# A change to a kernel

A Trainium2 kernel in raw Bass. Each change is traced through the code before it is run; then its result is given, and at the end why.

## The inputs

From the reference program:

~~~python
kernel_name = 'mk_seq_preln_d2_jaxref_r8_9f8cfd'
~~~

The reference program's inputs, by name, type and shape:

~~~text
L0_attn_x: float32 [4, 512, 256]
L0_attn_q_kernel: float32 [16, 256, 128]
L0_attn_kv_kernel: float32 [2, 8, 256, 128]
L0_attn_out_kernel: float32 [16, 128, 256]
L0_attn_q_norm_scale: float32 [128]
L0_attn_k_norm_scale: float32 [128]
L0_ffn_gate_w: float32 [16, 256]
L0_ffn_w1: float32 [16, 352, 256]
L0_ffn_w2: float32 [16, 256, 176]
L0_ffn_shared_w1: float32 [704, 256]
L0_ffn_shared_w2: float32 [256, 352]
L1_attn_Wq: float32 [256, 256]
L1_attn_Wk: float32 [256, 256]
L1_attn_Wv: float32 [256, 256]
L1_attn_Wo: float32 [256, 256]
L1_attn_bo: float32 [256]
L1_ffn_w1: float32 [1024, 256]
L1_ffn_b1: float32 [1024]
L1_ffn_w2: float32 [256, 1024]
L1_ffn_b2: float32 [256]
~~~

## The kernel

This version passes the check below. Parts that the changes do not touch are left out, as marked.

~~~python
from contextlib import ExitStack
import concourse.bass as bass
from concourse import mybir
F32 = mybir.dt.float32
F32R = mybir.dt.float32r
BF16 = mybir.dt.bfloat16
ALU = mybir.AluOpType
ACT = mybir.ActivationFunctionType
AX = mybir.AxisListType
P = 128
BATCHES, SEQ, D = 4, 512, 256
TT = SEQ // P
KT = D // P
NTILES = BATCHES * TT
LN_EPS = 1e-5
HEADS0, KV0, HD0 = 16, 8, 128
RMS_EPS = 1e-6
ATTN_SCALE0 = 0.08838834764831845
GROUPS = KV0
STEPS = GROUPS * TT
RAW_RING, QK_RING, PROB_RING = 9, 4, 3
LAST_LAG = 8
EXPERTS, INTER, TOP_K, SHARED = 16, 176, 6, 352
FEATS = EXPERTS * INTER + SHARED
FT = -(-FEATS // P)
PIECE = 32
HEADS1, HD1 = 16, 16
PAIRS = HEADS1 // 2
C_CHUNKS = PAIRS // 2 + 1
C_CHUNK = 2 * 2 * KT * P
VW = 32
MAX_ROW = 48
SCALE1 = 0.25
DFF = 1024
HT = DFF // P
H_RING = 3
ROUTE, ROUTED = 22, 16
SG_RING = 3
QUANT_EPS = 1e-8
def build(nc, dram, out):
    with ExitStack() as ctx:
        def sem(name):
            return ctx.enter_context(nc.semaphore(name))
        def sb(name, shape, dt=F32, where=None):
            return (where or ctx).enter_context(nc.sbuf_tensor(name, shape, dt))
        ps = ctx.enter_context(nc.psum_tensor("ps", [P, 8, 512], F32))
        x_res = sb("x_res", [P, NTILES, D])
# ... lines 48 to 56 left out
        ident = sb("ident", [P, P])
# ... lines 58 to 120 left out
        bo1 = sb("bo1", [P, D], where=part_c)
# ... lines 122 to 133 left out
        oT1 = sb("oT1", [P, 2, SEQ], where=part_c)
        oinv = sb("oinv", [P, 2, TT, 4], where=part_c)
        otok = sb("otok", [P, TT, D], where=part_c)
        oTn = sb("oTn", [P, KT, SEQ], where=part_c)
# ... lines 138 to 199 left out
        m_turned, qsm_ready = sem("m_turned"), sem("qsm_ready")
        st_ready, p1_ready = sem("st_ready"), sem("p1_ready")
        o1_ready, oT1_kept, o1_turned = sem("o1_ready"), sem("oT1_kept"), sem("o1_turned")
        o1_inv, o1_normed = sem("o1_inv"), sem("o1_normed")
        on_turned, oTn_ready, out1_ready = sem("on_turned"), sem("oTn_ready"), sem("out1_ready")
        out1_summed, out1_added = sem("out1_summed"), sem("out1_added")
        quant_step, wabs_summed, quantized = sem("quant_step"), sem("wabs_summed"), sem("quantized")
        h_ready, h_act, h_high, h_split, h_used = (
            sem("h_ready"), sem("h_act"), sem("h_high"), sem("h_split"), sem("h_used"))
        block = ctx.enter_context(nc.Block())
        def wait(eng, s, value):
            if not (isinstance(value, int) and value <= 0):
                eng.wait_ge(s, value)
        HEADS_AT = {34: (0, 1), 35: (2,), 36: (3, 4), 37: (5,), 38: (6, 7), 39: (8,)}
        OLD_HEADS_AT = {0: (9, 10), 1: (11, 12), 2: (13,), 3: (14,), 4: (15,)}
        EARLY_TURNS = 3
        OLD_STEPS = 8
        def heads_next(n, new, old):
            if n == STEPS + LAST_LAG - 1:
                return (OLD_HEADS_AT[0], 0) if new else ((), 0)
            if n + 1 in HEADS_AT:
                return (HEADS_AT[n + 1], 0) if new else ((), 0)
            return (OLD_HEADS_AT.get(n + 1, ()), -1) if old else ((), 0)
# ... lines 223 to 225 left out
        def slot_age(j):
            age = 1
            while sg_slot(j - age) != sg_slot(j):
                age += 1
            return age
        C_ORDER = (0, C_CHUNKS - 1, *range(1, C_CHUNKS - 1))
        C_SPLIT_AT = {0: C_ORDER[1:3], 1: C_ORDER[3:]}
# ... lines 233 to 236 left out
        def _(sp):
            sp.dma_start(ident[:], dram["c_ident"]).then_inc(consts_loaded, 16)
            sp.dma_start(x_res[:, 0:TT, :], dram["x"][0].rearrange("(t p) d -> p t d", p=P)).then_inc(x_loaded, 16)
            for i in range(GROUPS):
                sp.dma_start(wqkv_in[:, i], dram["wqkv"][:, i]).then_inc(wqkv_loaded[i], 16)
# ... lines 242 to 263 left out
            for name, dst in (("wo1", wo1), ("c_vones", vones)):
                sp.dma_start(dst[:], dram[name]).then_inc(c_rest_loaded, 16)
            sp.dma_start(bo1[:], dram["bo1"].unsqueeze(0).to_broadcast((P, D))).then_inc(c_rest_loaded, 16)
            for name, dst in (("wm1", wm1), ("wm2", wm2), ("b1m", b1m), ("b2m", b2m)):
                sp.dma_start(dst[:], dram[name]).then_inc(wd_loaded, 16)
            for b in range(BATCHES):
                sp.wait_ge(y_added, (BATCHES + b + 1) * TT)
                sp.dma_start(out[b].rearrange("(t p) d -> p t d", p=P),
                             x_res[:, b * TT:(b + 1) * TT, :]).then_inc(out_stored, 16)
            sp.wait_ge(out_stored, 16 * BATCHES)
        @block.gpsimd
        def _(pool):
# ... lines 276 to 280 left out
            def rstd(i):
                pool.wait_ge(ln_var, i + 1)
                nc.gpsimd.tensor_tensor(ln_rs[:], ln_ve[:], minus_half[:, 0:TT], ALU.pow).then_inc(ln_rstd, 1)
            rstd(0)
            def attention_step(b, n, new, old):
                heads, back = heads_next(n, new, old)
                def split_weights(h):
                    pool.wait_ge(wo0_high, (b + back) * HEADS0 + h + 1)
                    nc.gpsimd.tensor_tensor(wo_parts[1][:, h % 2, :], wo0[:, h, :], wo_parts[0][:, h % 2, :],
                                            ALU.subtract).then_inc(wo0_split, 1)
# ... lines 291 to 294 left out
                if new and n < STEPS:
                    k, s = b * STEPS + n, n % 2
                    pool.wait_ge(summed, k + 1)
                    if n >= 2:
                        pool.wait_ge(qk_normed, k - 1)
                    nc.gpsimd.tensor_tensor(msq[:, s, :], ssum[:, s, :], eps_sum[:], ALU.add).then_inc(meaned, 1)
                    pool.wait_ge(meaned, k + 1)
                    nc.gpsimd.tensor_tensor(rms[:, s, :], msq[:, s, :], minus_half[:, 0:3],
                                            ALU.pow).then_inc(rms_ready, 1)
                    pool.wait_ge(roped, k + 1)
                    nc.gpsimd.tensor_tensor(rope1[:, s, :], rope1[:, s, :], rope2[:, s, :],
                                            ALU.add).then_inc(rotated, 1)
                for h in heads[1:2]:
                    split_weights(h)
# ... lines 309 to 320 left out
        def _(dve):
            V = nc.vector
            def x_tile(b, t):
                return x_res[:, bass.ds(b * TT + t, 1), :].rearrange("p a d -> p (a d)")
            def norm_stats(i, b):
                for t in range(TT):
                    V.bn_stats(bn_st[:, t, :], x_tile(b, t)).then_inc(ln_stats, 1)
                dve.wait_ge(ln_stats, i * TT + TT)
                V.memset(spare[:, 0:1], 0.0)
                for t in range(TT):
                    V.bn_aggr(bn_mv[:, t, :], bn_st[:, t, :]).then_inc(ln_aggr, 1)
                dve.wait_ge(ln_aggr, i * TT + TT)
                V.tensor_scalar(ln_ve[:], bn_mv[:, :, 1], LN_EPS, None, ALU.add).then_inc(ln_var, 1)
            def norm_apply(i, b):
                dve.wait_ge(ln_rstd, i + 1)
                dve.wait_ge(xn_turned, i * KT + 1)
                for t in range(TT):
                    V.tensor_scalar(xn[:, t, :], x_tile(b, t), bn_mv[:, t, 0:1], ln_rs[:, t:t + 1],
                                    ALU.subtract, ALU.mult).then_inc(xn_ready, 1)
            def split_xnT(i):
                for c in range(KT):
                    dve.wait_ge(xnT_high, i * KT + c + 1)
                    V.tensor_tensor(xnT[1][:, c, :], ps[:, c, :], xnT[0][:, c, :], ALU.subtract
                                    ).then_inc(xnT_ready, 1)
# ... lines 345 to 349 left out
            def split_wqkv(g):
                dve.wait_ge(wqkv_high, g + 1)
                V.tensor_tensor(*(w[:, g].rearrange("p c f -> p (c f)") for w in (wqkv[1], wqkv_in, wqkv[0])),
                                ALU.subtract).then_inc(wqkv_split, 1)
# ... lines 354 to 367 left out
            def attention_step(b, n, new, old):
                heads, back = heads_next(n, new, old)
                def split_head(h):
                    dve.wait_ge(enc_high, (b + back) * HEADS0 + h + 1)
                    V.tensor_tensor(enc_parts[1][h % 2][:], encT[:, h, :], enc_parts[0][h % 2][:],
                                    ALU.subtract).then_inc(enc_split, 1)
# ... lines 374 to 427 left out
                if old and n in (6, 7):
                    half = n - 6
                    dve.wait_ge(out0_ready, b * 2 - 1 + half)
                    for t in (2 * half, 2 * half + 1):
                        V.tensor_tensor(x_tile(b - 1, t), ps[:, 6 + half, (t % 2) * D:(t % 2 + 1) * D],
                                        x_tile(b - 1, t), ALU.add).then_inc(out0_added, 1)
                    if n == 7:
                        dve.wait_ge(out0_added, b * TT)
# ... lines 436 to 454 left out
                def link(ins, wait_now=True):
                    links[0] += 1
                    ins.then_inc(route_step, 1)
                    if wait_now:
                        dve.wait_ge(route_step, b * ROUTE + (4 + links[0]))
# ... lines 460 to 488 left out
            def add_half(b, half):
                dve.wait_ge(y_turned, b * 2 + half + 1)
                for t in (2 * half, 2 * half + 1):
                    V.tensor_tensor(x_tile(b, t), ps[:, 7, (t % 2) * D:(t % 2 + 1) * D], x_tile(b, t),
                                    ALU.add).then_inc(y_added, 1)
            def expert_step(b, j, new, old):
                if new and isinstance(b, int) and j + 2 < FT:
# ... lines 496 to 500 left out
                def gated():
                    dve.wait_ge(silu_ready, b * FT + j + 1)
                    s = sg_slot(j)
                    V.tensor_tensor(sg[:, s, :], ps[:, 2 + j % 2, :], sg[:, s, :], ALU.mult).then_inc(gated_ready, 1)
# ... lines 505 to 507 left out
                if m is not None and (new if m >= 0 else old):
# ... lines 509 to 517 left out
                    V.tensor_tensor(moe_act[1][:, m % FT % 2, :], sg[:, s, :], moe_act[0][:, m % FT % 2, :],
                                    ALU.subtract).then_inc(act_ready, 1)
                elif old and j == 2:
                    add_half(b - 1, 0)
                if new and j == 0:
# ... lines 523 to 529 left out
            def split_moe(j):
                dve.wait_ge(moe_high, j + 1)
                V.tensor_tensor(w1moe[1][:, j], w1_in[:, j % 2], w1moe[0][:, j], ALU.subtract)
                V.tensor_tensor(w2moe[1][:, j, :], w2_in[:, j % 2, :], w2moe[0][:, j, :], ALU.subtract
                                ).then_inc(moe_split, 1)
# ... lines 535 to 548 left out
            def split_chunk(q):
                dve.wait_ge(wc_high, C_ORDER.index(q) + 1)
                V.tensor_tensor(wc[1][:, q, :], wc_in[:, q, :], wc[0][:, q, :], ALU.subtract).then_inc(wc_split, 1)
            split_chunk(C_ORDER[0])
            def pair_step(b, n, new, old):
                kb, kq, i_next = b * PAIRS, b * (PAIRS // 2), b + 2 * BATCHES + 1
                valid = lambda m: new if m >= 0 else old
                for i in range(2 * TT):
                    if valid(n - 1):
                        m = n - 1
                        h, t = i // TT, i % TT
                        dve.wait_ge(s1_ready, (kb + m) * 2 * TT + i + 1)
                        col = 64 * h + MAX_ROW
                        V.tensor_reduce(nm1[:, m % 2, t, col:col + 1], ps[:, 2 + i % 2, :], AX.X, ALU.max,
                                        negate=True).then_inc(s1_max, 1)
                    if i == 0 and valid(n - 2):
                        m = n - 2
                        k = kb + m
                        dve.wait_ge(m_turned, k + 1)
                        if old or m >= 2:
                            dve.wait_ge(st_ready, (k - 1) * 2 * TT)
                        V.tensor_tensor(qsm[:, m % 2, :], ps[:, 7, :], qst[:, m % 2, :], ALU.add
                                        ).then_inc(qsm_ready, 1)
                    if i == 5 and new:
                        k = kb + n
                        dve.wait_ge(qk1_hi, 2 * (k + 1))
                        if old or n >= 2:
                            dve.wait_ge(qsm_ready, k - 1)
                        V.scalar_tensor_tensor(qst[:, n % 2, :], qhi[:, n % 2, :], stack[:, 0:1], ps[:, 0, :],
                                               ALU.mult, ALU.add).then_inc(qk1_stacked, 1)
                        if old or n >= 4:
                            dve.wait_ge(st_ready, (k - 3) * 2 * TT)
                        V.scalar_tensor_tensor(kst[:, n % 4, :], khi[:, n % 2, :], stack[:, 1:2], ps[:, 1, :],
                                               ALU.mult, ALU.add).then_inc(qk1_stacked, 1)
                    if i == 5 and n % 2 == 1 and valid((n - 5) // 2):
                        u = (n - 5) // 2
                        c0 = (u % (PAIRS // 2)) * 4 * HD1
                        if u == 0 and old:
                            dve.wait_ge(on_turned, KT * b)
                        dve.wait_ge(o1_turned, kq + u + 1)
                        o4 = ps[:, 6, :].rearrange("p (t h c) -> p t h c", t=TT, h=4)
                        V.reciprocal(oinv[:, u % 2, :, :], o4[:, :, :, HD1]).then_inc(o1_inv, 1)
                        dve.wait_ge(o1_inv, kq + u + 1)
                        V.tensor_tensor(otok[:, :, c0:c0 + 4 * HD1].rearrange("p t (h c) -> p t h c", h=4),
                                        o4[:, :, :, 0:HD1], oinv[:, u % 2, :, :].unsqueeze(3).to_broadcast((P, TT, 4, HD1)),
                                        ALU.mult).then_inc(o1_normed, 1)
                if new and n in (2, 3):
                    for t in (2 * n - 4, 2 * n - 3):
                        dve.wait_ge(v_ready, b * TT + t + 1)
                        V.tensor_tensor(v1[:, t, :], ps[:, t % 2, :], vones[:], ALU.add).then_inc(v_kept, 1)
                if new and n == 4:
                    norm_stats(i_next, (b + 1) % BATCHES)
                if new and n == 6:
                    norm_apply(i_next, (b + 1) % BATCHES)
                if old and n == 5:
                    for half in range(2):
                        xs = x_res[:, bass.ds((b - 1) * TT + 2 * half, 2), :]
                        dve.wait_ge(out1_ready, 2 * b - 1 + half)
                        V.tensor_tensor(xs, ps[:, 7 - half, :].rearrange("p (t d) -> p t d", t=2), xs, ALU.add
                                        ).then_inc(out1_summed, 1)
                        dve.wait_ge(out1_summed, 2 * b - 1 + half)
                        V.tensor_tensor(xs, xs, bo1[:].unsqueeze(1).to_broadcast((P, 2, D)), ALU.add
                                        ).then_inc(out1_added, 1)
                if new and n == PAIRS - 1:
                    split_xnT(i_next)
            flat = [w[:].rearrange("p a f -> p (a f)") for w in (wm1, wm2)]
            tern = [w[:].rearrange("p a f -> p (a f)") for w in (wt1, wt2)]
            def ternary_scales():
                dve.wait_ge(wabs_summed, 1)
                V.tensor_scalar(wscl[:], ps[:, 0, 0:2], 1.0 / (DFF * D), QUANT_EPS, ALU.mult, ALU.max
                                ).then_inc(quant_step, 1)
                dve.wait_ge(quant_step, 4)
                V.tensor_scalar(whalf[:], wscl[:], 0.5, None, ALU.mult).then_inc(quant_step, 1)
                V.tensor_scalar(wmhalf[:], wscl[:], -0.5, None, ALU.mult).then_inc(quant_step, 1)
                dve.wait_ge(quant_step, 6)
            def ternary_weights(i):
                V.tensor_scalar(wneg[:, i, :], flat[i], wmhalf[:, i:i + 1], None, ALU.is_lt).then_inc(quant_step, 1)
                dve.wait_ge(quant_step, 7 + i)
                V.scalar_tensor_tensor(tern[i], flat[i], whalf[:, i:i + 1], wneg[:, i, :], ALU.is_gt, ALU.subtract
                                       ).then_inc(quantized, 1)
            V.memset(ones[:], 1.0).then_inc(quant_step, 1)
            for n in range(PAIRS):
                if n == 0:
                    dve.wait_ge(c_rest_loaded, 4 * 16)
                pair_step(0, n, True, False)
                for q in C_SPLIT_AT.get(n, ()):
                    split_chunk(q)
                if n >= PAIRS - 2:
                    i = n - (PAIRS - 2)
                    dve.wait_ge(wd_loaded, 4 * 16)
                    V.tensor_reduce(wabs[:, i:i + 1], flat[i], AX.X, ALU.add, apply_absolute_value=True
                                    ).then_inc(quant_step, 1)
            with dve.Fori(1, BATCHES) as b:
                for n in range(PAIRS):
                    pair_step(b, n, True, True)
            for n in range(6):
                pair_step(BATCHES, n, False, True)
                if n == 0:
                    ternary_scales()
                if n < 4 and n >= 2:
                    ternary_weights(n - 2)
            dve.wait_ge(out1_added, 2 * BATCHES)
            def mlp_step(b, f, new, old, following):
                i_next = b + 3 * BATCHES + 1
                if following and f == 2:
                    norm_stats(i_next, b + 1)
                if following and f == 4:
                    norm_apply(i_next, b + 1)
                m = hidden_split(f)
                if m is not None and (new if m >= 0 else old):
                    k, s = b * HT + m, m % HT % H_RING
                    dve.wait_ge(h_high, k + 1)
                    V.tensor_tensor(hact2[1][:, s, :], hact[:, s, :], hact2[0][:, s, :], ALU.subtract
                                    ).then_inc(h_split, 1)
                if following and f == HT:
                    split_xnT(i_next)
                if old and f in (2, 3):
                    half, i = f - 2, b + BATCHES - 1
                    dve.wait_ge(y_turned, i * 2 + half + 1)
                    for t in (2 * half, 2 * half + 1):
                        V.tensor_tensor(x_tile(b - 1, t), ps[:, 4 + half, (t % 2) * D:(t % 2 + 1) * D],
                                        x_tile(b - 1, t), ALU.add).then_inc(y_added, 1)
            for f in range(HT + 1):
                mlp_step(0, f, True, False, True)
# ... lines 673 to 680 left out
        def _(act):
            A = nc.scalar.activation
            def keep_xnT(i):
                for c in range(KT):
                    act.wait_ge(xn_turned, i * KT + c + 2)
                    A(xnT[0][:, c, :], ps[:, c, :], ACT.Copy).then_inc(xnT_high, 1)
            keep_xnT(0)
            def split_wqkv(g):
                act.wait_ge(wqkv_loaded[g], 16)
                A(*(w[:, g].rearrange("p c f -> p (c f)") for w in (wqkv[0], wqkv_in)), ACT.Copy
                  ).then_inc(wqkv_high, 1)
            split_wqkv(0)
            def attention_step(b, n, new, old):
                k0 = b * STEPS
                heads, back = heads_next(n, new, old)
                def split_head(h):
                    act.wait_ge(enc_ready, (b + back) * STEPS + (h // 2 + 1) * TT)
                    if h >= 2:
                        act.wait_ge(head_used, (b + back) * HEADS0 + h - 1)
                    A(enc_parts[0][h % 2][:], encT[:, h, :], ACT.Copy).then_inc(enc_high, 1)
                    A(wo_parts[0][:, h % 2, :], wo0[:, h, :], ACT.Copy).then_inc(wo0_high, 1)
                if new and 7 <= n < STEPS + 7:
                    m = n - 7
# ... lines 704 to 707 left out
                    kt = slice(1, 4, 2) if m % TT == 0 else slice(0, 4)
                    A(probT[:, s, kt, :], ps[:, 5, :].rearrange("p (a f) -> p a f", a=4)[:, kt, :], ACT.Copy
                      ).then_inc(probT_ready, 1)
                if new and n == STEPS + 1:
# ... lines 712 to 714 left out
                if new and n < STEPS:
                    k, s = k0 + n, n % 2
                    act.wait_ge(projected, k + 1)
                    A(raw[:, n % RAW_RING, :], ps[:, s, :], ACT.Copy).then_inc(raw_kept, 1)
                    if n >= 2:
                        act.wait_ge(rotated, k - 1)
                    A(sq[:, s, :], ps[:, s, 0:3 * P], ACT.Square).then_inc(squared, 1)
                if new and n >= 8:
# ... lines 723 to 725 left out
                    A(encT[:, 2 * g:2 * g + 2, t * P:(t + 1) * P],
                      ps[:, 6, 0:2 * P].rearrange("p (h f) -> p h f", h=2), ACT.Copy).then_inc(enc_ready, 1)
                if new and 4 <= n < STEPS + 4:
                    m = n - 4
# ... lines 730 to 739 left out
                if new and 2 <= n < STEPS + 2:
                    m = n - 2
                    act.wait_ge(qk_turned, k0 + m + 1)
                    A(qkT[:, m % QK_RING, :, :], ps[:, 5 if m < EARLY_TURNS else 2, 0:3 * P].rearrange("p (h f) -> p h f", h=3), ACT.Copy
                      ).then_inc(qkT_ready, 1)
                for h in heads[1:2]:
                    split_head(h)
                if old and n == 4:
                    act.wait_ge(out0_summed, b)
                    A(yT[:, 0, :], ps[:, 2, :], ACT.Copy).then_inc(out0_kept, 1)
                    act.wait_ge(head_used, b * HEADS0)
                    A(yT[:, 1, :], ps[:, 7, :], ACT.Copy).then_inc(out0_kept, 1)
            for n in range(STEPS + LAST_LAG):
                if n == LAST_LAG:
# ... lines 754 to 764 left out
            def split_moe(j):
                act.wait_ge(moe_loaded[j % 2], 32 * (j // 2 + 1))
                A(w1moe[0][:, j], w1_in[:, j % 2], ACT.Copy)
                A(w2moe[0][:, j, :], w2_in[:, j % 2, :], ACT.Copy).then_inc(moe_high, 1)
            def expert_step(b, j, new, old):
                if new and isinstance(b, int) and j + 2 < FT:
# ... lines 771 to 774 left out
                if m is not None and (new if m >= 0 else old):
# ... lines 776 to 778 left out
                    if old or m >= 2:
                        act.wait_ge(y_used, k - age + 1)
                    A(moe_act[0][:, m % FT % 2, :], sg[:, sg_slot(m), :], ACT.Copy).then_inc(act_high, 1)
                if new and j == FT:
                    keep_xnT(b + BATCHES + 1)
# ... lines 784 to 788 left out
                if old and j == 1:
                    act.wait_ge(y_used, b * FT)
                    for c in range(KT):
                        A(yT[:, c, :], ps[:, 4 + c, :], ACT.Copy).then_inc(yT_ready, 1)
            def silu(b, j, old):
                k, age = b * FT + j, slot_age(j)
                act.wait_ge(gu_ready, k + 1)
                if old or j >= age:
                    act.wait_ge(act_ready, k - age + 1)
                A(sg[:, sg_slot(j), :], ps[:, j % 2, :], ACT.Silu).then_inc(silu_ready, 1)
            act.wait_ge(wb_loaded, 16)
            A(gate[0][:], gate_in, ACT.Copy).then_inc(gate_high, 1)
            split_moe(0)
            split_moe(1)
# ... lines 803 to 809 left out
            def split_chunk(q):
                act.wait_ge(wc_loaded[q], 16)
                A(wc[0][:, q, :], wc_in[:, q, :], ACT.Copy).then_inc(wc_high, 1)
            split_chunk(C_ORDER[0])
            def pair_step(b, n, new, old):
                kb, kq = b * PAIRS, b * (PAIRS // 2)
                valid = lambda m: new if m >= 0 else old
                for i in range(2 * TT):
                    if valid(n - 2):
                        m = n - 2
                        h, c, u = i // TT, i % TT, m // 2
                        if i == 0 and (old or m >= 4):
                            act.wait_ge(o1_ready, kq + u - 1)
                        act.wait_ge(st_ready, (kb + m) * 2 * TT + i + 1)
                        A(pT1[:, u % 2, 2 * (m % 2) + h, c, :], ps[:, 4 + i % 2, :], ACT.Exp, scale=SCALE1
                          ).then_inc(p1_ready, 1)
                    if new and i == 3:
                        k = kb + n
                        act.wait_ge(qk1_ready, k + 1)
                        if old or n >= 2:
                            act.wait_ge(qk1_stacked, 2 * (k - 1))
                        A(qhi[:, n % 2, :], ps[:, 0, :], ACT.Copy).then_inc(qk1_hi, 1)
                        A(khi[:, n % 2, :], ps[:, 1, :], ACT.Identity, bias=stack[:, 2:3]).then_inc(qk1_hi, 1)
                    if old and n == 4 and i in (1, 7):
                        c = i // 7
                        act.wait_ge(on_turned, KT * b - 1 + c)
                        A(oTn[:, c, :], ps[:, 6 + c, :], ACT.Copy).then_inc(oTn_ready, 1)
                if n % 2 == 0 and valid((n - 4) // 2):
                    u = (n - 4) // 2
                    act.wait_ge(o1_ready, kq + u + 1)
                    if old or u >= 2:
                        act.wait_ge(o1_turned, kq + u - 1)
                    A(oT1[:, u % 2, :], ps[:, 6, :], ACT.Copy).then_inc(oT1_kept, 1)
                if new and n == PAIRS - 1:
                    keep_xnT(b + 2 * BATCHES + 1)
            act.wait_ge(c_rest_loaded, 4 * 16)
            for n in range(PAIRS):
                if n == 4:
                    act.wait_ge(wc_split, C_CHUNKS)
                pair_step(0, n, True, False)
                for q in C_SPLIT_AT.get(n, ()):
                    split_chunk(q)
            with act.Fori(1, BATCHES) as b:
                for n in range(PAIRS):
                    pair_step(b, n, True, True)
            for n in range(5):
                pair_step(BATCHES, n, False, True)
            act.wait_ge(wd_loaded, 4 * 16)
            def mlp_step(b, f, new, old, following):
                if new and f < HT:
                    k, s, age = b * HT + f, f % H_RING, hidden_age(f)
                    act.wait_ge(h_ready, k + 1)
                    if old or f >= age:
                        act.wait_ge(h_split, k - age + 1)
                    A(hact[:, s, :], ps[:, 2 + f % 2, :], ACT.Gelu, bias=b1m[:, f:f + 1]).then_inc(h_act, 1)
                    act.wait_ge(h_act, k + 1)
                    if old or f >= age:
                        act.wait_ge(h_used, k - age + 1)
                    A(hact2[0][:, s, :], hact[:, s, :], ACT.Copy).then_inc(h_high, 1)
                if following and f == HT:
                    keep_xnT(b + 3 * BATCHES + 1)
                if old and f == 0:
                    act.wait_ge(h_used, b * HT)
                    for c in range(KT):
                        A(yT[:, c, :], ps[:, 6 + c, :], ACT.Identity, bias=b2m[:, c:c + 1]).then_inc(yT_ready, 1)
# ... lines 875 to 883 left out
        def _(pe):
            MM, T = nc.tensor.matmul, nc.tensor.transpose
            def split_product(out, left, right, first, last):
                MM(out, left[0], right[1], start=first, stop=False)
                MM(out, left[1], right[0], start=False, stop=False)
                return MM(out, left[0], right[0], start=False, stop=last)
            def turn_xn(i):
                pe.wait_ge(xn_ready, i * TT + TT)
                for c in range(KT):
                    for t in range(TT):
                        ins = T(ps[:, c, t * P:(t + 1) * P], xn[:, t, c * P:(c + 1) * P], ident[:])
                    ins.then_inc(xn_turned, 1)
            pe.wait_ge(consts_loaded, 16)
            pe.wait_ge(masks_loaded, 32)
            turn_xn(0)
            def attention_step(b, n, new, old):
# ... lines 900 to 919 left out
                if new and n >= 8:
# ... lines 921 to 923 left out
                    if m >= 1:
                        pe.wait_ge(enc_ready, k)
                    elif old:
                        pe.wait_ge(out0_added, b * TT - 2)
                    parts = (1,) if t == 0 else (0, 1)
                    for part in parts:
                        ins = MM(ps[:, 6, 0:2 * P], raw[:, (m - 1 + part) % RAW_RING, 3 * P:4 * P],
                                 probT[:, s, part::2, :], start=part == parts[0], stop=part == 1)
                    ins.then_inc(attended, 1)
# ... lines 933 to 1008 left out
            def turn_half(b, half):
                for t in (2 * half, 2 * half + 1):
                    for c in range(KT):
                        ins = T(ps[:, 7, (t % 2) * D + c * P:(t % 2) * D + (c + 1) * P],
                                yT[:, c, t * P:(t + 1) * P], ident[:])
                ins.then_inc(y_turned, 1)
            def expert_step(b, j, new, old):
                k = b * FT + j
                def combine(m):
                    if old or m >= 1:
                        pe.wait_ge(weighted, b * FT + m)
                    MM(ps[:, 6, :], sel[:, m % FT, :], cpieces[:], start=True, stop=True).then_inc(c_ready, 1)
                def down(m):
                    pe.wait_ge(act_ready, b * FT + m + 1)
                    if old and m == 0:
                        pe.wait_ge(yT_ready, b * KT)
                    for c in range(KT):
                        ins = split_product(ps[:, 4 + c, :], [w[:, m % FT, c * P:(c + 1) * P] for w in w2moe],
                                            [a[:, m % FT % 2, :] for a in moe_act], m % FT == 0, m % FT == FT - 1)
                    ins.then_inc(y_used, 1)
# ... lines 1029 to 1054 left out
                if new and j == 1:
                    pe.wait_ge(route_step, b * ROUTE + (4 + ROUTED))
                    for t in range(TT):
                        ins = T(ps[0:PIECE, 7, t * P:(t + 1) * P], comb[:, t, :], ident[:])
                    ins.then_inc(comb_turned, 1)
                if new and j == 2:
# ... lines 1061 to 1085 left out
            def pair_step(b, n, new, old):
                kb, kq = b * PAIRS, b * (PAIRS // 2)
                valid = lambda m: new if m >= 0 else old
                if new and n == 0:
                    pe.wait_ge(xnT_ready, (b + 2 * BATCHES) * KT + KT)
                if not old and n % 2 == 0:
                    pe.wait_ge(wc_split, C_ORDER.index(n // 2) + 1)
                for i in range(2 * TT + 2):
                    if valid(n - 1) and i < 2 * TT:
                        m = n - 1
                        k = kb + m
                        h, t = i // TT, i % TT
                        rows = slice(64 * h, 64 * h + 64)
                        if i == 0:
                            pe.wait_ge(qk1_stacked, 2 * (k + 1))
                        if old or m >= 1 or i >= 2:
                            pe.wait_ge(s1_max, k * 2 * TT + i - 1)
                        MM(ps[:, 2 + i % 2, :], qst[rows, m % 2, t * P:(t + 1) * P], kst[rows, m % 4, :],
                           start=True, stop=True).then_inc(s1_ready, 1)
                    if old and n == 4 and i in (0, 5):
                        c = i // 5
                        pe.wait_ge(o1_normed, kq)
                        if c == 1 and new:
                            pe.wait_ge(qsm_ready, kb + 3)
                        for t in range(TT):
                            ins = T(ps[:, 6 + c, t * P:(t + 1) * P], otok[:, t, c * P:(c + 1) * P], ident[:])
                        ins.then_inc(on_turned, 1)
                    if i == 0 and valid(n - 2):
                        m = n - 2
                        k = kb + m
                        pe.wait_ge(s1_max, (k + 1) * 2 * TT)
                        if old or m >= 1:
                            pe.wait_ge(qsm_ready, k)
                        if old and n == 5:
                            pe.wait_ge(oTn_ready, KT * b)
                        if old and n == 6:
                            pe.wait_ge(out1_summed, 2 * b - 1)
                        for t in range(TT):
                            ins = T(ps[:, 7, t * P:(t + 1) * P], nm1[:, m % 2, t, :], ident[:])
                        ins.then_inc(m_turned, 1)
                    if new and i < 2 * KT:
                        k = kb + n
                        if i == 0:
                            if old or n >= 1:
                                pe.wait_ge(qk1_stacked, 2 * k)
                            if n in (3, 4):
                                pe.wait_ge(v_kept, b * TT + 2 * n - 4)
                        bank, c = i // KT, i % KT
                        ins = split_product(ps[:, bank, :], [w[:, n, bank, c, :] for w in wqk1],
                                            [x[:, c, :] for x in xnT], c == 0, c == KT - 1)
                        if i == 2 * KT - 1:
                            ins.then_inc(qk1_ready, 1)
                    if valid(n - 2) and i >= 2:
                        m, e = n - 2, i - 2
                        k = kb + m
                        h, t = e // TT, e % TT
                        rows = slice(64 * h, 64 * h + 64)
                        if e == 0:
                            pe.wait_ge(qsm_ready, k + 1)
                        if old or m >= 1 or e >= 2:
                            pe.wait_ge(p1_ready, k * 2 * TT + e - 1)
                        MM(ps[:, 4 + e % 2, :], kst[rows, m % 4, t * P:(t + 1) * P], qsm[rows, m % 2, :],
                           start=True, stop=True).then_inc(st_ready, 1)
                    if n % 2 == 0 and valid((n - 4) // 2) and 4 <= i < 4 + TT:
                        u, c = (n - 4) // 2, i - 4
                        if c == 0:
                            pe.wait_ge(p1_ready, (kb + 2 * u + 2) * 2 * TT)
                            if old or u >= 1:
                                pe.wait_ge(o1_normed, kq + u)
                            if old and n == 4:
                                pe.wait_ge(oTn_ready, KT * b - 1)
                            if old and n == 6:
                                pe.wait_ge(out1_summed, 2 * b)
                        for h in range(4):
                            col = (4 * (u % (PAIRS // 2)) + h) * VW
                            ins = MM(ps[VW * h:VW * (h + 1), 6, :], v1[:, c, col:col + VW],
                                     pT1[:, u % 2, h, c, :], start=c == 0, stop=c == TT - 1,
                                     tile_position=(0, VW * h), skip_group_check=True)
                        if c == TT - 1:
                            ins.then_inc(o1_ready, 1)
                    if n % 2 == 1 and valid((n - 5) // 2) and i == 3:
                        u = (n - 5) // 2
                        pe.wait_ge(oT1_kept, kq + u + 1)
                        for t in range(TT):
                            ins = T(ps[:, 6, t * P:(t + 1) * P], oT1[:, u % 2, t * P:(t + 1) * P], ident[:])
                        ins.then_inc(o1_turned, 1)
                    if old and n == 5 and i in (5, 8):
                        half = i // 8
                        pe.wait_ge(oTn_ready, KT * b)
                        if new:
                            if half == 0:
                                pe.wait_ge(qsm_ready, kb + 4)
                            else:
                                pe.wait_ge(o1_normed, kq + 1)
                        for t in (2 * half, 2 * half + 1):
                            for c in range(KT):
                                ins = MM(ps[:, 7 - half, (t % 2) * D:(t % 2 + 1) * D],
                                         oTn[:, c, t * P:(t + 1) * P], wo1[:, c, :], start=c == 0, stop=c == KT - 1)
                        ins.then_inc(out1_ready, 1)
                if new and n in (2, 3):
                    pe.wait_ge(qk1_stacked, 2 * (kb + n + 1))
                    if n == 2:
                        pe.wait_ge(c_rest_loaded, 4 * 16)
                        pe.wait_ge(wc_split, C_CHUNKS)
                    for t in (2 * n - 4, 2 * n - 3):
                        for c in range(KT):
                            ins = split_product(ps[:, t % 2, :], [x[:, c, t * P:(t + 1) * P] for x in xnT],
                                                [w[:, c, :] for w in wv1], c == 0, c == KT - 1)
                        ins.then_inc(v_ready, 1)
                if new and n == PAIRS - 1:
                    pe.wait_ge(qk1_stacked, 2 * (kb + PAIRS))
                    turn_xn(b + 2 * BATCHES + 1)
            for n in range(PAIRS):
                pair_step(0, n, True, False)
            with pe.Fori(1, BATCHES) as b:
                for n in range(PAIRS):
                    pair_step(b, n, True, True)
            pe.wait_ge(quant_step, 3)
            pe.wait_ge(xnT_ready, 3 * BATCHES * KT + KT)
            MM(ps[:, 0, 0:2], ones[:], wabs[:], start=True, stop=True).then_inc(wabs_summed, 1)
            for n in range(6):
                pair_step(BATCHES, n, False, True)
            pe.wait_ge(out1_added, 2 * BATCHES)
            def mlp_step(b, f, new, old, following):
                def down(m):
                    pe.wait_ge(h_split, b * HT + m + 1)
                    if old and m == 0:
                        pe.wait_ge(yT_ready, (b + BATCHES) * KT)
                    for c in range(KT):
                        for part in (1, 0):
                            ins = MM(ps[:, 6 + c, :], wt2[:, m % HT, c * P:(c + 1) * P],
                                     hact2[part][:, m % HT % H_RING, :], start=m % HT == 0 and part == 1,
                                     stop=m % HT == HT - 1 and part == 0)
                    ins.then_inc(h_used, 1)
                m = hidden_used(f)
                if following and f == HT:
                    turn_xn(b + 3 * BATCHES + 1)
                if f in (0, HT) and (new if m >= 0 else old):
                    down(m)
                if new and f < HT:
                    k = b * HT + f
                    if f == 0:
                        pe.wait_ge(xnT_ready, (b + 3 * BATCHES) * KT + KT)
                    if old or f >= 2:
                        pe.wait_ge(h_act, k - 1)
                    for c in range(KT):
                        for part in (1, 0):
                            ins = MM(ps[:, 2 + f % 2, :], wt1[:, c, f * P:(f + 1) * P], xnT[part][:, c, :],
                                     start=c == 0 and part == 1, stop=c == KT - 1 and part == 0)
                    ins.then_inc(h_ready, 1)
                if new and m is not None and 0 < f < HT:
                    down(m)
                if old and f in (2, 3):
                    half, i = f - 2, b + BATCHES - 1
                    pe.wait_ge(yT_ready, i * KT + KT)
                    for t in (2 * half, 2 * half + 1):
                        for c in range(KT):
                            ins = T(ps[:, 4 + half, (t % 2) * D + c * P:(t % 2) * D + (c + 1) * P],
                                    yT[:, c, t * P:(t + 1) * P], ident[:])
                    ins.then_inc(y_turned, 1)
            pe.wait_ge(quantized, 2)
# ... lines 1247 to 1255 left out
def kernel(**inputs):
# ... lines 1257 to 1259 left out
    def tiles(a, k):
        return np.ascontiguousarray(a.reshape(k, P, -1).transpose(1, 0, 2))
# ... lines 1262 to 1274 left out
    for half in range(2):
# ... lines 1276 to 1283 left out
    for src in (g["L1_attn_Wq"], g["L1_attn_Wk"]):
        w = np.zeros((D, HEADS1, 4, HD1), np.float32)
        w[:, :, 0:3, :] = src.reshape(D, HEADS1, 1, HD1)
        qk.append(tiles(w.reshape(D, -1), KT).reshape(P, KT, PAIRS, P).transpose(0, 2, 1, 3))
    w = np.zeros((D, HEADS1, VW), np.float32)
    w[:, :, 0:HD1] = g["L1_attn_Wv"].reshape(D, HEADS1, HD1)
    arrays["wc"] = np.concatenate([np.stack(qk, 2).reshape(P, C_CHUNKS - 1, C_CHUNK),
                                   tiles(w.reshape(D, -1), KT).reshape(P, 1, C_CHUNK)], 1)
    arrays["wo1"] = tiles(g["L1_attn_Wo"], KT)
    arrays["bo1"] = g["L1_attn_bo"]
    arrays["wm1"] = tiles(g["L1_ffn_w1"].T, KT)
    arrays["wm2"] = tiles(g["L1_ffn_w2"].T, HT)
# ... lines 1296 to 1321 left out
    for name, a in arrays.items():
        a = np.ascontiguousarray(a)
        feeds[f"in_{name}"] = a
        dram[name] = nc.dram_tensor(f"in_{name}", a.shape, mybir.dt.from_np(a.dtype), kind="ExternalInput").ap()
    out = nc.dram_tensor("out_x", (BATCHES, SEQ, D), F32, kind="ExternalOutput").ap()
# ... lines 1327 to 1330 left out
~~~

## The check

Each version is built for the chip and then run in the instruction-level simulator with its race detector on. The run must end, and the outputs must be finite and agree with the reference within bounds. A version can fail by a data race, a semaphore race, a deadlock, NaN or inf, wrong values, a read of memory that it has not written, or a refusal by the build. The simulator fills memory that was never written with NaN and refuses most reads of bytes that still belong to an earlier tile.

## Change 1, to the kernel above

~~~diff
--- before.py
+++ after.py
@@ -580,18 +580,27 @@
                             dve.wait_ge(st_ready, (k - 3) * 2 * TT)
                         V.scalar_tensor_tensor(kst[:, n % 4, :], khi[:, n % 2, :], stack[:, 1:2], ps[:, 1, :],
                                                ALU.mult, ALU.add).then_inc(qk1_stacked, 1)
-                    if i == 5 and n % 2 == 1 and valid((n - 5) // 2):
-                        u = (n - 5) // 2
+                    if i == 5 and n % 2 == 0 and valid((n - 6) // 2):
+                        u = (n - 6) // 2
                         c0 = (u % (PAIRS // 2)) * 4 * HD1
                         if u == 0 and old:
                             dve.wait_ge(on_turned, KT * b)
                         dve.wait_ge(o1_turned, kq + u + 1)
-                        o4 = ps[:, 6, :].rearrange("p (t h c) -> p t h c", t=TT, h=4)
+                        o4 = ps[:, 7, :].rearrange("p (t h c) -> p t h c", t=TT, h=4)
                         V.reciprocal(oinv[:, u % 2, :, :], o4[:, :, :, HD1]).then_inc(o1_inv, 1)
                         dve.wait_ge(o1_inv, kq + u + 1)
                         V.tensor_tensor(otok[:, :, c0:c0 + 4 * HD1].rearrange("p t (h c) -> p t h c", h=4),
                                         o4[:, :, :, 0:HD1], oinv[:, u % 2, :, :].unsqueeze(3).to_broadcast((P, TT, 4, HD1)),
                                         ALU.mult).then_inc(o1_normed, 1)
+                    if old and n == 7 and i in (4, 7):
+                        half = i // 7
+                        xs = x_res[:, bass.ds((b - 1) * TT + 2 * half, 2), :]
+                        dve.wait_ge(out1_ready, 2 * b - 1 + half)
+                        V.tensor_tensor(xs, ps[:, 7, :].rearrange("p (t d) -> p t d", t=2), xs, ALU.add
+                                        ).then_inc(out1_summed, 1)
+                        dve.wait_ge(out1_summed, 2 * b - 1 + half)
+                        V.tensor_tensor(xs, xs, bo1[:].unsqueeze(1).to_broadcast((P, 2, D)), ALU.add
+                                        ).then_inc(out1_added, 1)
                 if new and n in (2, 3):
                     for t in (2 * n - 4, 2 * n - 3):
                         dve.wait_ge(v_ready, b * TT + t + 1)
@@ -600,15 +609,6 @@
                     norm_stats(i_next, (b + 1) % BATCHES)
                 if new and n == 6:
                     norm_apply(i_next, (b + 1) % BATCHES)
-                if old and n == 5:
-                    for half in range(2):
-                        xs = x_res[:, bass.ds((b - 1) * TT + 2 * half, 2), :]
-                        dve.wait_ge(out1_ready, 2 * b - 1 + half)
-                        V.tensor_tensor(xs, ps[:, 7 - half, :].rearrange("p (t d) -> p t d", t=2), xs, ALU.add
-                                        ).then_inc(out1_summed, 1)
-                        dve.wait_ge(out1_summed, 2 * b - 1 + half)
-                        V.tensor_tensor(xs, xs, bo1[:].unsqueeze(1).to_broadcast((P, 2, D)), ALU.add
-                                        ).then_inc(out1_added, 1)
                 if new and n == PAIRS - 1:
                     split_xnT(i_next)
             flat = [w[:].rearrange("p a f -> p (a f)") for w in (wm1, wm2)]
@@ -641,7 +641,7 @@
             with dve.Fori(1, BATCHES) as b:
                 for n in range(PAIRS):
                     pair_step(b, n, True, True)
-            for n in range(6):
+            for n in range(PAIRS):
                 pair_step(BATCHES, n, False, True)
                 if n == 0:
                     ternary_scales()
@@ -823,19 +823,19 @@
                         act.wait_ge(st_ready, (kb + m) * 2 * TT + i + 1)
                         A(pT1[:, u % 2, 2 * (m % 2) + h, c, :], ps[:, 4 + i % 2, :], ACT.Exp, scale=SCALE1
                           ).then_inc(p1_ready, 1)
-                    if new and i == 3:
+                    if new and i == 2:
                         k = kb + n
                         act.wait_ge(qk1_ready, k + 1)
                         if old or n >= 2:
                             act.wait_ge(qk1_stacked, 2 * (k - 1))
                         A(qhi[:, n % 2, :], ps[:, 0, :], ACT.Copy).then_inc(qk1_hi, 1)
                         A(khi[:, n % 2, :], ps[:, 1, :], ACT.Identity, bias=stack[:, 2:3]).then_inc(qk1_hi, 1)
-                    if old and n == 4 and i in (1, 7):
-                        c = i // 7
+                    if old and n == 5 and i in (3, 6):
+                        c = i // 6
                         act.wait_ge(on_turned, KT * b - 1 + c)
-                        A(oTn[:, c, :], ps[:, 6 + c, :], ACT.Copy).then_inc(oTn_ready, 1)
-                if n % 2 == 0 and valid((n - 4) // 2):
-                    u = (n - 4) // 2
+                        A(oTn[:, c, :], ps[:, 7, :], ACT.Copy).then_inc(oTn_ready, 1)
+                if n % 2 == 1 and valid((n - 5) // 2):
+                    u = (n - 5) // 2
                     act.wait_ge(o1_ready, kq + u + 1)
                     if old or u >= 2:
                         act.wait_ge(o1_turned, kq + u - 1)
@@ -852,7 +852,7 @@
             with act.Fori(1, BATCHES) as b:
                 for n in range(PAIRS):
                     pair_step(b, n, True, True)
-            for n in range(5):
+            for n in range(6):
                 pair_step(BATCHES, n, False, True)
             act.wait_ge(wd_loaded, 4 * 16)
             def mlp_step(b, f, new, old, following):
@@ -1102,13 +1102,15 @@
                             pe.wait_ge(s1_max, k * 2 * TT + i - 1)
                         MM(ps[:, 2 + i % 2, :], qst[rows, m % 2, t * P:(t + 1) * P], kst[rows, m % 4, :],
                            start=True, stop=True).then_inc(s1_ready, 1)
-                    if old and n == 4 and i in (0, 5):
-                        c = i // 5
+                    if old and n == 5 and i in (3, 7):
+                        c = i // 7
                         pe.wait_ge(o1_normed, kq)
-                        if c == 1 and new:
-                            pe.wait_ge(qsm_ready, kb + 3)
+                        if new:
+                            pe.wait_ge(qsm_ready, kb + n - 1)
+                        if c == 1:
+                            pe.wait_ge(oTn_ready, KT * b - 1)
                         for t in range(TT):
-                            ins = T(ps[:, 6 + c, t * P:(t + 1) * P], otok[:, t, c * P:(c + 1) * P], ident[:])
+                            ins = T(ps[:, 7, t * P:(t + 1) * P], otok[:, t, c * P:(c + 1) * P], ident[:])
                         ins.then_inc(on_turned, 1)
                     if i == 0 and valid(n - 2):
                         m = n - 2
@@ -1116,10 +1118,10 @@
                         pe.wait_ge(s1_max, (k + 1) * 2 * TT)
                         if old or m >= 1:
                             pe.wait_ge(qsm_ready, k)
-                        if old and n == 5:
+                        if n % 2 == 1 and valid((n - 7) // 2):
+                            pe.wait_ge(o1_normed, kq + (n - 7) // 2 + 1)
+                        if old and n == 6:
                             pe.wait_ge(oTn_ready, KT * b)
-                        if old and n == 6:
-                            pe.wait_ge(out1_summed, 2 * b - 1)
                         for t in range(TT):
                             ins = T(ps[:, 7, t * P:(t + 1) * P], nm1[:, m % 2, t, :], ident[:])
                         ins.then_inc(m_turned, 1)
@@ -1146,16 +1148,12 @@
                             pe.wait_ge(p1_ready, k * 2 * TT + e - 1)
                         MM(ps[:, 4 + e % 2, :], kst[rows, m % 4, t * P:(t + 1) * P], qsm[rows, m % 2, :],
                            start=True, stop=True).then_inc(st_ready, 1)
-                    if n % 2 == 0 and valid((n - 4) // 2) and 4 <= i < 4 + TT:
-                        u, c = (n - 4) // 2, i - 4
+                    if valid(n // 2 - 2) and i in (5, 7):
+                        u, c = n // 2 - 2, n % 2 * 2 + i // 7
                         if c == 0:
                             pe.wait_ge(p1_ready, (kb + 2 * u + 2) * 2 * TT)
                             if old or u >= 1:
-                                pe.wait_ge(o1_normed, kq + u)
-                            if old and n == 4:
-                                pe.wait_ge(oTn_ready, KT * b - 1)
-                            if old and n == 6:
-                                pe.wait_ge(out1_summed, 2 * b)
+                                pe.wait_ge(oT1_kept, kq + u)
                         for h in range(4):
                             col = (4 * (u % (PAIRS // 2)) + h) * VW
                             ins = MM(ps[VW * h:VW * (h + 1), 6, :], v1[:, c, col:col + VW],
@@ -1163,23 +1161,26 @@
                                      tile_position=(0, VW * h), skip_group_check=True)
                         if c == TT - 1:
                             ins.then_inc(o1_ready, 1)
-                    if n % 2 == 1 and valid((n - 5) // 2) and i == 3:
-                        u = (n - 5) // 2
+                    if n % 2 == 0 and valid((n - 6) // 2) and i == 3:
+                        u = (n - 6) // 2
                         pe.wait_ge(oT1_kept, kq + u + 1)
+                        if valid(n - 2):
+                            pe.wait_ge(qsm_ready, kb + n - 1)
+                        else:
+                            pe.wait_ge(o1_normed, kq + u)
                         for t in range(TT):
-                            ins = T(ps[:, 6, t * P:(t + 1) * P], oT1[:, u % 2, t * P:(t + 1) * P], ident[:])
+                            ins = T(ps[:, 7, t * P:(t + 1) * P], oT1[:, u % 2, t * P:(t + 1) * P], ident[:])
                         ins.then_inc(o1_turned, 1)
-                    if old and n == 5 and i in (5, 8):
-                        half = i // 8
+                    if old and n == 7 and i in (3, 6):
+                        half = i // 6
                         pe.wait_ge(oTn_ready, KT * b)
-                        if new:
-                            if half == 0:
-                                pe.wait_ge(qsm_ready, kb + 4)
-                            else:
-                                pe.wait_ge(o1_normed, kq + 1)
+                        if half == 1:
+                            pe.wait_ge(out1_summed, 2 * b - 1)
+                        elif new:
+                            pe.wait_ge(qsm_ready, kb + n - 1)
                         for t in (2 * half, 2 * half + 1):
                             for c in range(KT):
-                                ins = MM(ps[:, 7 - half, (t % 2) * D:(t % 2 + 1) * D],
+                                ins = MM(ps[:, 7, (t % 2) * D:(t % 2 + 1) * D],
                                          oTn[:, c, t * P:(t + 1) * P], wo1[:, c, :], start=c == 0, stop=c == KT - 1)
                         ins.then_inc(out1_ready, 1)
                 if new and n in (2, 3):
@@ -1195,6 +1196,8 @@
                 if new and n == PAIRS - 1:
                     pe.wait_ge(qk1_stacked, 2 * (kb + PAIRS))
                     turn_xn(b + 2 * BATCHES + 1)
+                if old and n == PAIRS - 1:
+                    pe.wait_ge(out1_summed, 2 * b)
             for n in range(PAIRS):
                 pair_step(0, n, True, False)
             with pe.Fori(1, BATCHES) as b:
@@ -1203,9 +1206,8 @@
             pe.wait_ge(quant_step, 3)
             pe.wait_ge(xnT_ready, 3 * BATCHES * KT + KT)
             MM(ps[:, 0, 0:2], ones[:], wabs[:], start=True, stop=True).then_inc(wabs_summed, 1)
-            for n in range(6):
+            for n in range(PAIRS):
                 pair_step(BATCHES, n, False, True)
-            pe.wait_ge(out1_added, 2 * BATCHES)
             def mlp_step(b, f, new, old, following):
                 def down(m):
                     pe.wait_ge(h_split, b * HT + m + 1)
~~~

### Trace

1. Hunks, in order.
- DVE: the `oinv`/`otok` normalisation moves from odd n, `u=(n-5)//2`, bank 6 to even n, `u=(n-6)//2`, bank 7. The out1 adds move from after step 5 (banks 7 and 6) to step 7 at i=4 and 7, both from bank 7.
- DVE tail: `range(6)` becomes `range(PAIRS)`.
- ACT: the `qhi`/`khi` copies move from i=3 to i=2. The `oTn` copies move from n=4 to n=5, i=3 and 6, bank 7. The `oT1` copy moves to odd n. The tail goes from 5 to 6 steps.
- PE: the `otok` turns move to n=5, i=3 and 7, bank 7. The waits on the `nm1` turn change. The o1 product is split over an even and an odd step at i=5 and 7. The `oT1` turn moves to even n, i=3, bank 7. out1 moves to n=7, i=3 and 6, bank 7. An `out1_summed` wait is added at the end of step 7. The tail gets 8 steps and the `out1_added` wait goes.

2. Bank 6 now has PE writing o1 and ACT reading it through `A(oT1[:, u % 2, :], ps[:, 6, :]`. With `u, c = n // 2 - 2, n % 2 * 2 + i // 7`, n=4 gives u=0 with c=0 (i=5) and c=1 (i=7); n=5 gives c=2 and c=3. So every c occurs once, `start` at c=0 and `stop` at c=3. Does anything else touch bank 6 between the halves? The turns, `otok` turns and out1 all name bank 7 now, so no `start` clears the open group's bits. At c=0 `pe.wait_ge(oT1_kept, kq + u)` covers the previous u's ACT read. At b=1, n=0, u=-2 and kq=4: the value is 2, which ACT reaches at b=0, n=7 (u=1). The order holds.

3. `v1` is rewritten by DVE for the new batch while the old batch's last group (u=-1) is split over n=2 and 3. Could a new `v1` tile reach an old product? At n=2 PE reads `v1[:, 0]` and `v1[:, 1]`, then issues the v product for t=0,1 at the end of the step, with `v_ready`. At n=3 it reads tiles 2 and 3, then t=2,3 follow. DVE writes each tile only after `v_ready, b * TT + t + 1`, and the Trainium skill's TensorE page says matmuls complete in program order. The halves line up with the tiles.

4. `pT1` slots: at n=6 ACT writes u=2 into slot 0 behind `o1_ready, kq + u - 1` = kq+1, given at PE n=5, i=7. At n=4, u=1 takes slot 1 behind `o1_ready` kq, given at PE n=3, i=7. PE's c=0 wait at n=4 is `p1_ready, (kb + 2) * 8`, met by ACT step 3 (m=1). No cycle arises: each wait points to an earlier step.

5. Bank 7 in a loop step with even n, for example n=6, b=1 (kb=8, kq=4). The i=0 `nm1` turn waits `oTn_ready, KT * b`. DVE reads it for `qsm` (m=4, count 13). At i=3 the `oT1` turn waits `qsm_ready, kb + n - 1` = 13 and `oT1_kept, kq + 1`, given by ACT at the end of step 5. DVE reads the turn at i=5 and increments `o1_normed` to 5. At n=7 the `nm1` turn waits `o1_normed, kq + (n - 7) // 2 + 1` = 5. For n=1, 3 and 5 that formula gives kq-2, kq-1 and kq, against u=-3, -2 and -1 normalised in steps 0, 2 and 4. All counts agree.

6. Bank 7 at n=5. The `nm1` turn at i=0 and the `qsm` read (count kb+4) come first; the `otok` turn c=0 at i=3 waits `o1_normed, kq` and `qsm_ready, kb + 4`. ACT copies at i=3 on `on_turned, KT * b - 1`. The c=1 turn at PE i=7 waits `oTn_ready, KT * b - 1`. Can this stall? ACT's i=3 exp needs st e=3, issued at PE i=5, before i=7. ACT's i=6 copy needs e=6 at PE i=8, after the c=1 turn; that needs exp 4 only. PE n=6, i=0 then waits both copies. It progresses.

7. Bank 7 at n=7. PE i=3 half 0 waits `qsm_ready, kb + 6`, the m=5 read. DVE at i=4 needs s1 of PE i=4, behind half 0, and increments `out1_summed` to 2b-1. PE at i=6 waits that before half 1; its s1 needs max 4 only, which DVE issues ahead of the add. DVE i=7 reads half 1 after `out1_ready` 2b. The new end wait `out1_summed, 2 * b` stands before the next batch's `nm1` turn. `turn_xn` ahead of it needs `qk1_stacked`, from DVE i=5, and `xn_ready`, from step 6. DVE's `split_xnT` comes after i=7, so there is no ring.

8. `otok` and `oTn` reuse. DVE writes u=0 at n=6 after `on_turned, KT * b`; the c=1 turn was at n=5. The `otok` turn needs u=-1, normalised at n=4, i=5. `oTn` is overwritten at n=5 of the next batch; out1 had read it at n=7, and the `on_turned` that ACT waits on is a later PE instruction. `oT1` slots wait `o1_turned, kq + u - 1`, two groups back. Covered.

9. ACT `qhi` at i=2 waits `qk1_ready`, given at PE i=3. The exp before it needs st e=2 at PE i=4, which waits only `p1_ready` +1. DVE's `qk1_hi` wait at i=5 follows. Banks 0 and 1 still pass PE to ACT to DVE to PE by `qk1_hi` and `qk1_stacked`, and the v products still wait `qk1_stacked`. The move only advances the copies.

10. Tail, b=4, kb=32, kq=16. At n=0 `valid(-2)` holds: `qsm_ready` 31. At n=2 the else branch waits `o1_normed` 14. Is the n=1 `nm1` turn still unread then? At n=1 the e=0 st product waited `qsm_ready` 32, so it was read. n=4 waits 15. n=5 takes the `otok` turns behind `o1_normed` 16, with ACT's sixth step copying. n=7 does out1 without `qsm_ready`; bank 7 was last read by ACT, covered by `oTn_ready, KT * b`. DVE reaches n=7 in its tail, and the counts end at 8.

11. The removed PE wait `out1_added, 2 * BATCHES` went with bank reuse in the MLP. Bank 7 is covered by `out1_summed` 8, bank 6 by `oT1_kept` 16, banks 2 and 3 by the n=1 `s1_max` wait, banks 4 and 5 by `p1_ready` 256 at n=2, and bank 0 by the `quantized` wait behind `ternary_scales`. PE reads no `x_res`, and DVE keeps its own `out1_added` wait.

12. `x_res`: out1 adds into b-1 at step 7, while `norm_stats` reads b+1, or batch 0 at b=3, whose add ended two batches earlier with several DVE waits between. The last batch is stored only after `y_added`. Operands stay legal: each DVE add has at most one PSUM input, and ACT reads fp32 PSUM.

13. The left-out lines of these blocks are not judged. No fault follows from the printed ones. The riskiest access is the second out1 half written into bank 7, closed by `pe.wait_ge(out1_summed, 2 * b - 1)`, with the end-of-step `2 * b` wait protecting the next batch. The forecast is that the version passes.

Verdict before the run: it passes the check (chance of passing: 90 in 100).

### Result

The version failed with a data race.

~~~text
RaceCondition: Single-core race (core 0)
WRITE(hact_hi) without proper synchronization with prior op READ(bo1) which is DVE instruction #2359, but this WRITE is only synchronized with DVE instructions through #2358.
Prior Instruction I-3955 : DVE TensorTensor wait:S[out1_summed]>=8 out=[dt.float32@x_res_set+3584:[[4096, 128], [1, 512]]] in=[dt.float32@x_res_set+3584:[[4096, 128], [1, 512]], dt.float32@bo1_set:[[256, 128], [0, 2], [1, 256]]] op=AluOpType.add  update:S[out1_added]++1
Current Instruction I-6549 : ACT Activation wait:S[h_act]>=3 out=[dt.float32r@hact_hi_set+1024:[[1536, 128], [1, 512]]] in=[dt.float32@hact_set+1024:[[1536, 128], [1, 512]], 0, 1, 0] func=ActivationFunctionType.Copy  update:S[h_high]++1
~~~

## Trying a fix

The unsynchronised write is ACT's `A(hact2[0][:, s, :], hact[:, s, :], ACT.Copy)`: offset 1024 is slot 2, and `h_act` >= 3 puts it at f=2 of the first MLP batch. The prior op is DVE's last bias add, on `x_res` from offset 3584 (tiles 14 and 15), which waits `out1_summed` >= 8 and reads `bo1`. The two buffers share bytes, as `bo1` lives in `part_c`. The change removed PE's `out1_added, 2 * BATCHES` wait, leaving `out1_summed, 2 * b` = 8. That count comes from the sum before the bias add, likely DVE #2358, so `h_ready` orders ACT behind #2358 but not #2359. Step 11 weighed only PSUM banks and `x_res`. A repair can order ACT's MLP writes after `out1_added` 8. Restoring PE's wait does so through `h_ready`; one on ACT would also serve, but PE's gates the whole phase. PE's other `out1_summed` waits protect bank 7 only.

~~~diff
--- before.py
+++ after.py
@@ -1209,4 +1209,5 @@
             for n in range(PAIRS):
                 pair_step(BATCHES, n, False, True)
+            pe.wait_ge(out1_added, 2 * BATCHES)
             def mlp_step(b, f, new, old, following):
                 def down(m):
~~~

Every `h_ready` now follows `out1_added` 8, so each ACT write of `hact` and `hact2` follows the last `bo1` read. DVE makes eight such increments, and the last needs only `out1_ready` 8, which PE gives before the wait, so no deadlock arises. The remaining risk is another reuse of `part_c` bytes, hidden in left-out allocation lines. PE's own reads of `oTn` and `wo1` precede `h_ready`, which makes that risk small. Chance of passing: 91 in 100.

The patched version passed the check.

The run confirms that restoring PE's wait closes the race and that the kernel finishes with right values; the patched version was not run on a chip. The patch cures the fault but takes back one removed line and the overlap of PE's first MLP products with the last bias add. A wait on ACT before its first `hact` write looks sufficient. The forecast's "the last needs only `out1_ready` 8" is false: that add also waits `out1_summed` 8, which DVE supplies itself.

## Why change 1 failed

The deciding rule, that engines meet only through semaphores, is in the Trainium skill's overview. Before the change, PE's wait for all the bias adds stood in front of the MLP and ordered ACT's writes through `h_ready`. On a chip the order is equally missing and an early write would spoil the bias, but several matmuls and activations lie between; actual harm is likely rare and was not run.

The trace in hindsight. Step 11 went wrong: "The removed PE wait `out1_added, 2 * BATCHES` went with bank reuse in the MLP." It assumed that the wait guarded PSUM only and closed SBUF with "PE reads no `x_res`, and DVE keeps its own `out1_added` wait". DVE's wait holds back DVE, not ACT's writes up to f=2, and ACT, which also writes SBUF in the MLP, was not examined.

The line `bo1 = sb("bo1", [P, D], where=part_c)` shows a buffer placed in the scope `part_c` and not in the default one, and the removed wait stood at a phase boundary. Following ACT's printed waits up to f=2 back through PE would have shown that none covers the last bias add. The exact overlap with `hact_hi` rests on left-out allocation lines and is confirmed by the message.

The patched version keeps the moves that steps 2 to 10 recount, and it passes. Step 13 named the wrong riskiest access, the second out1 half in bank 7, and its forecast of a pass was wrong because it took over step 11's result.

To carry over. When a wait at a phase boundary is removed or replaced by one on an earlier semaphore, list every engine that was ordered through it and check that its writes into reused SBUF still follow the last read and the last write of the buffers that held those bytes, not only that PSUM banks are free.
